# A change to a kernel

A Trainium2 kernel in raw Bass. Each change is traced through the code before it is run; then its result is given, and at the end why.

## The inputs

From the reference program:

~~~python
kernel_name = 'mk_flamingo_gated_d4_seqx_r8_5ed4c8'
~~~

The reference program's inputs, by name, type and shape:

~~~text
x: float32 [16, 128, 256]
ctx_2048: float32 [16, 128, 256]
g_xattn: float32 [4]
g_ffn: float32 [4]
L0_xattn_time_decay: float32 [256]
L0_xattn_time_first: float32 [256]
L0_ffn_input2: float32 [256, 256]
L0_ffn_scale: float32 []
L0_ffn_scale1: float32 []
L1_xattn_Wh: float32 [2, 128, 128]
L1_xattn_wg_w: float32 [256, 256]
L1_xattn_wo_w: float32 [256, 256]
L1_xattn_gn_gamma: float32 [256]
L1_xattn_gn_beta: float32 [256]
L1_ffn_gate_w: float32 [256, 32]
L1_ffn_wg: float32 [32, 256, 96]
L1_ffn_wu: float32 [32, 256, 96]
L1_ffn_wd: float32 [32, 96, 256]
L1_ffn_sg: float32 [256, 192]
L1_ffn_su: float32 [256, 192]
L1_ffn_sd: float32 [192, 256]
L2_ffn_gate_w: float32 [704, 256]
L2_ffn_up_w: float32 [704, 256]
L2_ffn_down_w: float32 [256, 704]
L2_ffn_gate_s: float32 [704]
L2_ffn_up_s: float32 [704]
L2_ffn_down_s: float32 [256]
L3_ffn_gate_w: float32 [1024, 256]
L3_ffn_gate_b: float32 [1024]
L3_ffn_val_w: float32 [1024, 256]
L3_ffn_val_b: float32 [1024]
L3_ffn_out_w: float32 [256, 1024]
L3_ffn_out_b: float32 [256]
~~~

## The kernel

This version passes the check below. Parts that the changes do not touch are left out, as marked.

~~~python
from contextlib import ExitStack
import concourse.bass as bass
from concourse import mybir
B, T, C = 16, 128, 256
P = 128
CH = C // P
GB = 4
NG = B // GB
W = GB * T
EPS = 1e-5
GN_EPS = 1e-3
F32 = mybir.dt.float32
F32R = mybir.dt.float32r
BF16 = mybir.dt.bfloat16
I32 = mybir.dt.int32
ALU = mybir.AluOpType
ACT = mybir.ActivationFunctionType
AX = mybir.AxisListType
class Steps:
    def __init__(self, eng, sem, base=0, guard=None):
        self.eng, self.sem, self.base, self.guard, self.n = eng, sem, base, guard, 0
    def on(self, ins):
        self.n += 1
        ins.then_inc(self.sem, 1)
    def __call__(self, ins):
        self.on(ins)
        self.eng.wait_ge(self.sem, self.base + self.n)
        if self.guard:
            self.eng.sem_inc(self.guard, 1)
class Phase:
    def __init__(self, nc, ctx, name):
        self.nc, self.ctx, self.name = nc, ctx, name
        self.sems = []
        ctx.callback(self.clear)
    def clear(self):
        nums = sorted(self.sems)
        while nums:
            n = 1
            while n < len(nums) and nums[n] == nums[0] + n:
                n += 1
            self.nc.gpsimd.sem_clear(range(nums[0], nums[0] + n))
            nums = nums[n:]
    def sem(self, name):
        s = self.ctx.enter_context(self.nc.semaphore(f"{self.name}_{name}"))
        self.sems.append(s.num)
        return s
    def sb(self, name, shape, dt=F32):
        return self.ctx.enter_context(self.nc.sbuf_tensor(f"{self.name}_{name}", shape, dt))
    def ps(self, name, shape, dt=F32):
        return self.ctx.enter_context(self.nc.psum_tensor(f"{self.name}_ps_{name}", shape, dt))
class Norm:
    GUESS = float(0x5F3759DF)
    def __init__(self, ph, stats, eps, scale=1.0):
        self.stats, self.eps, self.scale = stats, eps, scale
        self.mean = ph.sb("mean", [P, B])
        self.rstd = ph.sb("rstd", [P, B])
        self.t = ph.sb("norm_tmp", [P, 4, B])
        self.chain = ph.sem("norm_chain")
# ... lines 59 to 78 left out
    def apply(self, nc, out, x, b):
        return nc.vector.tensor_scalar(out, x[:, b], self.mean[:, bass.ds(b, 1)], self.rstd[:, bass.ds(b, 1)],
                                       ALU.subtract, ALU.mult)
# ... lines 82 to 90 left out
        def _(sp):
            sp.dma_start(g.x[:], a["x"].rearrange("b t c -> t b c")).then_inc(loaded, 16)
            sp.dma_start(gates_in[:], a["gates"]).then_inc(loaded, 16)
            sp.dma_start(g.ident[:], a["ident"]).then_inc(loaded, 16)
            sp.wait_ge(loaded, 48)
        @block.scalar
        def _(act):
            act.wait_ge(loaded, 48)
            nc.scalar.activation(g.gates[:], gates_in[:], ACT.Tanh).then_inc(tanh_done, 1)
        @block.vector
        def _(dve):
            dve.wait_ge(loaded, 48)
            nc.vector.tensor_copy(g.ident_bf[:], g.ident[:]).then_inc(bf_done, 1)
            with dve.Fori(0, B) as b:
                nc.vector.bn_stats(g.stats[:, b], g.x[:, b]).then_inc(stats, 1)
            dve.wait_ge(stats, B)
# ... lines 107 to 139 left out
    def column(t, k, lo, hi):
        return t[:, k].rearrange("p h (b t) -> p (h b) t", t=T)[:, :, lo:hi]
    with nc.Block() as block:
        @block.sync
        def _(sp):
            sp.dma_start(decay_in[:], a["decay"]).then_inc(decay_loaded, 16)
            for k in range(2):
                sp.dma_start(v[:, k], v_dram[k]).then_inc(v_loaded[k], 16)
            with sp.Fori(1, NG // 2) as j:
                for k in range(2):
                    sp.wait_ge(x_done, (2 * j + k - 1) * GB)
                    sp.dma_start(v[:, k], v_dram[2 * j + k]).then_inc(v_loaded[k], 16)
# ... lines 152 to 166 left out
        def _(pool):
            with pool.Fori(0, NG // 2) as j:
                for k in range(2):
                    pool.wait_ge(e_ready, 2 * j + k + 1)
                    pool.wait_ge(v_loaded[k], 16 * j + 16)
                    nc.gpsimd.tensor_tensor(e1v[:, k], e1[:, k], v[:, k], ALU.mult)
                    nc.gpsimd.tensor_tensor(e2v[:, k], e2[:, k], v[:, k], ALU.mult).then_inc(ev_ready, 1)
# ... lines 174 to 230 left out
EXPONENT_BITS = 0x7F800000
# ... lines 232 to 256 left out
    def round_e4m3(step, out, src, power):
        step(nc.vector.tensor_scalar(power.bitcast(I32), src.bitcast(I32), EXPONENT_BITS, None, ALU.bitwise_and))
        step(nc.vector.tensor_scalar(power, power, E4M3_LEAST, MAGIC_FP8, ALU.max, ALU.mult))
        step(nc.vector.tensor_tensor(src, src, power, ALU.add))
        return nc.vector.tensor_tensor(out, src, power, ALU.subtract)
    with nc.Block() as block:
        @block.sync
        def _(sp):
            sp.dma_start(w_in[:], a["fp8_w"]).then_inc(w_loaded, 16)
            sp.dma_start(scales[:], a["fp8_scales"]).then_inc(w_loaded, 16)
# ... lines 267 to 293 left out
        def _(act):
            with act.Fori(0, NG // 2) as j:
                for k in range(2):
                    act.wait_ge(qt_made, 2 * j + k + 1)
                    nc.scalar.copy(qt[:, k], psq[k][:]).then_inc(qt_ready, 1)
# ... lines 299 to 316 left out
RH = 2
# ... lines 318 to 351 left out
        def _(sp):
            sp.dma_start(wh[:], a["ret_wh"]).then_inc(w_loaded, 16)
            sp.dma_start(wg[:], a["ret_wg"]).then_inc(w_loaded, 16)
            sp.dma_start(mask[:], a["ret_mask"]).then_inc(w_loaded, 16)
            for k in range(2):
                sp.dma_start(ct[:, k], c_dram[k]).then_inc(c_loaded[k], 16)
            with sp.Fori(1, NG // 2) as j:
                for k in range(2):
                    sp.wait_ge(v_made, 2 * j + k - 1)
                    sp.dma_start(ct[:, k], c_dram[2 * j + k]).then_inc(c_loaded[k], 16)
# ... lines 362 to 380 left out
        def _(act):
            with act.Fori(0, NG) as n:
                act.wait_ge(xt_made, n + 1)
                nc.scalar.copy(xt[:], ps_a[:]).then_inc(xt_ready, 1)
                act.wait_ge(q_made, n + 1)
                nc.scalar.copy(qt[:], ps_b[:]).then_inc(q_ready, 1)
                act.wait_ge(w_made, n + 1)
                nc.scalar.activation(g.w[:, bass.ds(n * GB, GB)].rearrange("p b c -> p (b c)"),
                                     ps_c[:].rearrange("p a b -> p (a b)"), ACT.Relu).then_inc(w_ready, 1)
            act.wait_ge(w_ready, NG)
# ... lines 391 to 460 left out
    def over_batches(t):
        return t[:].rearrange("p (o c) -> p o c", o=1).to_broadcast([P, GB, C])
    with nc.Block() as block:
        @block.sync
        def _(sp):
            sp.dma_start(wo[:], a["ret_wo"]).then_inc(w_loaded, 16)
            sp.dma_start(gamma[:], a["ret_gamma"]).then_inc(w_loaded, 16)
            sp.dma_start(beta[:], a["ret_beta"]).then_inc(w_loaded, 16)
        @block.scalar
        def _(act):
            with act.Fori(0, NG // 2) as j:
                for k in range(2):
                    act.wait_ge(o_made, 2 * j + k + 1)
                    dst = o[:, bass.ds((2 * j + k) * GB, GB)].rearrange("p b (h c) -> p h b c", h=RH)
                    nc.scalar.copy(dst, pso[k][:]).then_inc(o_ready, 1)
            with act.Fori(0, NG // 2) as j:
                for k in range(2):
                    act.wait_ge(yt_made, 2 * j + k + 1)
                    nc.scalar.copy(yt[:, k], pso[k][:].rearrange("p h b c -> p h (b c)")).then_inc(yt_ready, 1)
# ... lines 480 to 534 left out
def retention_phase(nc, ctx, a, g):
    ph = Phase(nc, ctx, "keep")
    g.v = ph.sb("v", [P, B, C])
    g.w = ph.sb("w", [P, B, C])
    g.at = ph.sb("at", [P, RH, T])
    with ExitStack() as inner:
        retention_scores_phase(nc, inner, a, g)
    with ExitStack() as inner:
        retention_out_phase(nc, inner, a, g)
TOK = B * T
NE, TOP, FE, FS = 32, 6, 96, 192
CR = 2 * (NE + 1)
PADS = 8
# ... lines 548 to 582 left out
            def _(sp):
                sp.dma_start(gate_w[:], a["moe_gate_w"]).then_inc(w_loaded, 16)
# ... lines 585 to 643 left out
        def _(pool):
            with pool.Fori(0, NG // 2) as j:
                for k in range(2):
                    n = 2 * j + k
                    pool.wait_ge(high_ready, n + 1)
                    for h in range(CH):
                        nc.gpsimd.tensor_tensor(g.xl[:, h, bass.ds(n * W, W)], xt[:, k, h],
                                                g.xh[:, h, bass.ds(n * W, W)], ALU.subtract).then_inc(low_ready, 1)
            pool.wait_ge(low_ready, CH * NG)
# ... lines 653 to 678 left out
def gated_ffn(nc, ctx, a, g, name, groups, weights, gate, combine=None, scales=None):
# ... lines 680 to 698 left out
    silu_ready = ph.sem("silu_ready")
    prod_ready = ph.sem("prod_ready")
    hid_ready = ph.sem("hid_ready")
    hid_h_ready = ph.sem("hid_h_ready")
    hid_l_ready = ph.sem("hid_l_ready")
    down_done = ph.sem("down_done")
    x_done = ph.sem("x_done")
    stats_done = ph.sem("stats_done")
    chain = ph.sem("chain")
    tiles = sum(groups)
    if combine:
        sel_raw = ph.sb("sel_raw", [CR, most * P])
        sel = ph.sb("sel", [CR, tiles * P], F32R)
        psc = [ph.ps(f"c{i}", [P, W]) for i in range(2)]
        sel_chain = ph.sem("sel_chain")
    if scales:
        unit = ph.sb("unit", [P, 2, tiles])
        down_in = ph.sb("down_in", [P, C])
        down = ph.sb("down", [P, C])
        scaled = ph.sb("scaled", [P, GB, C])
    CHUNKS = TOK // W
    starts = [sum(groups[:i]) for i in range(len(groups))]
    counts = [CHUNKS * s for s in starts]
    with nc.Block() as block:
        @block.sync
        def _(sp):
            if scales:
                sp.dma_start(unit[:], a[scales[0]]).then_inc(small_loaded, 16)
                sp.dma_start(down_in[:], a[scales[1]]).then_inc(small_loaded, 16)
            for grp, n in enumerate(groups):
                if combine:
                    if grp:
                        sp.wait_ge(small_ready, grp)
                    sp.dma_start(sel_raw[:, 0:n * P], a[combine][:, starts[grp] * P:(starts[grp] + n) * P]).then_inc(
                        small_loaded, 16)
                if grp:
                    sp.wait_ge(low_ready, grp)
                sp.dma_start(raw[:, 0:n], a[weights][starts[grp]:starts[grp] + n].rearrange("n p w -> p n w")).then_inc(
                    loaded, 16)
        def split_high(act, grp):
            n = groups[grp]
            act.wait_ge(loaded, 16 * (grp + 1))
            if grp >= 2:
                act.wait_ge(down_done, 1 + counts[grp - 1])
            nc.scalar.copy(high[grp % 2][:, 0:n], raw[:, 0:n]).then_inc(high_ready, 1)
        def split_low(pool, grp):
            n = groups[grp]
            pool.wait_ge(high_ready, grp + 1)
            if grp >= 2:
                pool.wait_ge(down_done, 1 + counts[grp - 1])
            nc.gpsimd.tensor_tensor(low[grp % 2][:, 0:n], raw[:, 0:n], high[grp % 2][:, 0:n], ALU.subtract).then_inc(
                low_ready, 1)
        @block.scalar
        def _(act):
            split_high(act, 0)
            for grp, n in enumerate(groups):
                if grp + 1 < len(groups):
                    split_high(act, grp + 1)
                with act.Fori(0, CHUNKS) as c:
                    for t in range(n):
                        idx = counts[grp] + n * c + t
                        act.wait_ge(gu_made, idx + 1)
                        act.wait_ge(prod_ready, 1 + idx - 1 if t >= 2 else 1 + counts[grp] + n * c)
                        kw = {"scale": unit[:, 0, starts[grp] + t:starts[grp] + t + 1]} if scales else {}
                        nc.scalar.activation(silu[:, t % 2], psg[t % 2][:], ACT.Silu, **kw).then_inc(silu_ready, 1)
                        act.wait_ge(hid_ready, idx + 1)
                        act.wait_ge(down_done, 1 + idx - 2 if t >= 3 else 1 + counts[grp] + n * c)
                        nc.scalar.copy(hid_h[:, t % 3], hid[:, t % 2]).then_inc(hid_h_ready, 1)
        @block.gpsimd
        def _(pool):
            split_low(pool, 0)
            for grp, n in enumerate(groups):
                if grp + 1 < len(groups):
                    split_low(pool, grp + 1)
                with pool.Fori(0, CHUNKS) as c:
                    for t in range(n):
                        idx = counts[grp] + n * c + t
                        pool.wait_ge(hid_h_ready, idx + 1)
                        nc.gpsimd.tensor_tensor(hid_l[:, t % 3], hid[:, t % 2], hid_h[:, t % 3],
                                                ALU.subtract).then_inc(hid_l_ready, 1)
        @block.vector
        def _(dve):
            nc.vector.engine_nop().then_inc(prod_ready, 1)
            nc.vector.engine_nop().then_inc(x_done, 1)
            nc.vector.engine_nop().then_inc(hid_l_ready, 1)
            if scales:
                dve.wait_ge(small_loaded, 32)
                nc.vector.tensor_scalar(down[:], down_in[:], g.gates[:, gate:gate + 1], None, ALU.mult).then_inc(
                    small_ready, 1)
                dve.wait_ge(small_ready, 1)
            for grp, n in enumerate(groups):
                if combine:
                    dve.wait_ge(small_loaded, 16 * (grp + 1))
                    nc.vector.tensor_copy(sel[:, starts[grp] * P:(starts[grp] + n) * P], sel_raw[:, 0:n * P]).then_inc(
                        small_ready, 1)
                with dve.Fori(0, CHUNKS) as c:
                    for t in range(n):
                        idx = counts[grp] + n * c + t
                        dve.wait_ge(silu_ready, idx + 1)
                        dve.wait_ge(hid_l_ready, 1 + idx - 1 if t >= 2 else 1 + counts[grp] + n * c)
                        if combine:
                            nc.vector.tensor_tensor(prod[:, t % 2], silu[:, t % 2], psu[t % 2][:], ALU.mult).then_inc(
                                prod_ready, 1)
                            dve.wait_ge(prod_ready, 1 + idx + 1)
                            nc.vector.tensor_tensor(hid[:, t % 2], prod[:, t % 2], psc[t % 2][:], ALU.mult).then_inc(
                                hid_ready, 1)
                        else:
                            u = starts[grp] + t
                            nc.vector.scalar_tensor_tensor(hid[:, t % 2], psu[t % 2][:], unit[:, 1, u:u + 1],
                                                           silu[:, t % 2], ALU.mult, ALU.mult).then_inc(hid_ready, 1)
                            nc.vector.engine_nop().then_inc(prod_ready, 1)
                    dve.wait_ge(down_done, 1 + counts[grp] + n * c + n)
                    xs = g.x[:, bass.ds(c * GB, GB)]
                    ys = psy[:].rearrange("p (b c) -> p b c", c=C)
                    if scales:
                        wide = down[:].rearrange("p (o c) -> p o c", o=1).to_broadcast([P, GB, C])
                        nc.vector.tensor_tensor(scaled[:], ys, wide, ALU.mult).then_inc(chain, 1)
                        dve.wait_ge(chain, CHUNKS * grp + c + 1)
                        nc.vector.tensor_tensor(xs, scaled[:], xs, ALU.add).then_inc(x_done, 1)
                    else:
                        nc.vector.scalar_tensor_tensor(xs, ys, g.gates[:, gate:gate + 1], xs, ALU.mult,
                                                       ALU.add).then_inc(x_done, 1)
            dve.wait_ge(x_done, 1 + CHUNKS * len(groups))
            with dve.Fori(0, B) as b:
                nc.vector.bn_stats(g.stats[:, b], g.x[:, b]).then_inc(stats_done, 1)
            dve.wait_ge(stats_done, B)
        @block.tensor
        def _(pe):
            pe.sem_inc(down_done, 1)
            for grp, n in enumerate(groups):
                wh, wl = high[grp % 2], low[grp % 2]
                pe.wait_ge(low_ready, grp + 1)
                if combine:
                    pe.wait_ge(small_ready, grp + 1)
                def up(c, t):
                    idx = counts[grp] + n * c + t
                    if t >= 2:
                        pe.wait_ge(hid_ready, idx - 1)
                    elif not (grp == 0):
                        pe.wait_ge(hid_ready, counts[grp] + n * c)
                    else:
                        pe.wait_ge(prod_ready, 1 + counts[grp] + n * c)
                        pe.wait_ge(down_done, 1 + counts[grp] + n * c)
                    cols = bass.ds(c * W, W)
                    for dst, off in ((psg[t % 2], 0), (psu[t % 2], C)):
                        m = 0
                        for h in range(CH):
                            at = slice(off + h * P, off + (h + 1) * P)
                            for wt, xt in ((wh, g.xh), (wl, g.xh), (wh, g.xl)):
                                ins = nc.tensor.matmul(dst[:], wt[:, t, at], xt[:, h, cols], start=(m == 0),
                                                       stop=(m == 3 * CH - 1))
                                m += 1
                    if combine:
                        u = starts[grp] + t
                        ins = nc.tensor.matmul(psc[t % 2][:], sel[:, u * P:(u + 1) * P], g.cbt[:, cols], start=True,
                                               stop=True)
                    ins.then_inc(gu_made, 1)
                def down_product(c, t):
                    idx = counts[grp] + n * c + t
                    pe.wait_ge(hid_l_ready, 1 + idx + 1)
                    if t == 0:
                        pe.wait_ge(x_done, 1 + CHUNKS * grp + c)
                    for i in range(GB):
                        at = slice(i * T, (i + 1) * T)
                        for m, (ht, wt) in enumerate(((hid_h, wh), (hid_h, wl), (hid_l, wh))):
                            ins = nc.tensor.matmul(psy[:, i * C:(i + 1) * C], ht[:, t % 3, at], wt[:, t, 2 * C:3 * C],
                                                   start=(t == 0 and m == 0 and i % 2 == 0),
                                                   stop=(t == n - 1 and m == 2), skip_group_check=True)
                    ins.then_inc(down_done, 1)
                with pe.Fori(0, CHUNKS) as c:
                    for t in range(n + 2):
                        if t < n:
                            up(c, t)
                        if t >= 2:
                            down_product(c, t - 2)
def experts_phase(nc, ctx, a, g):
    ph = Phase(nc, ctx, "exp")
    g.xh = ph.sb("xh", [P, CH, TOK], F32R)
    g.xl = ph.sb("xl", [P, CH, TOK], F32R)
    g.cbt = ph.sb("cbt", [CR, TOK], F32R)
    with ExitStack() as inner:
        split_norm(nc, inner, a, g, "router", True)
    with ExitStack() as inner:
        gated_ffn(nc, inner, a, g, "moe", [6, 6, 6, 4, 4], "moe_w", 5, combine="moe_sel")
def swiglu_phase(nc, ctx, a, g):
    ph = Phase(nc, ctx, "swi")
    g.xh = ph.sb("xh", [P, CH, TOK], F32R)
    g.xl = ph.sb("xl", [P, CH, TOK], F32R)
    with ExitStack() as inner:
        split_norm(nc, inner, a, g, "swi_norm", False)
    with ExitStack() as inner:
        gated_ffn(nc, inner, a, g, "ffn", [6], "swi_w", 6, scales=("swi_unit", "swi_down"))
HT = 8
BLK = 32
NBLK = P // BLK
NGRP = T // BLK
MAXROW = 3 * HT
SB = C // BLK
VC = NBLK * HT + NBLK
NS = 2 * NGRP
ON_VECTOR = (1, 4, 6)
def wait(eng, sem, value):
    if not isinstance(value, int) or value > 0:
        eng.wait_ge(sem, value)
def pipeline(eng, first, last, count, behind, ahead, body):
    lo = behind + (behind + first) % 2
    rounds = (count - ahead - lo) // 2
    for b in range(first, lo):
        body(b, b % 2)
    with eng.Fori(0, rounds) as j:
        for i in range(2):
            body(2 * j + (lo + i), (lo + i) % 2)
    for b in range(lo + 2 * rounds, last + 1):
        body(b, b % 2)
def within(b):
    return not isinstance(b, int) or 0 <= b < B
def channel_attention_phase(nc, ctx, a, g):
    ph = Phase(nc, ctx, "ca")
    norm = Norm(ph, g.stats, EPS)
    rstd_s = ph.sb("rstd_s", [P, B])
    sel_raw = ph.sb("sel_raw", [P, 2, NGRP, P])
    sel = ph.sb("sel", [P, 2, NGRP, P], F32R)
    spread = ph.sb("spread", [P, 2, C], F32R)
    pick = ph.sb("pick", [P, 2])
    jmask = ph.sb("jmask", [P, NBLK])
    kin = ph.sb("kin", [P, 2, NGRP, C])
    khi = ph.sb("khi", [P, NGRP, C], F32R)
    kst = ph.sb("kst", [P, NGRP, C], F32R)
    kbd = [ph.sb(f"kbd{i}", [P, NGRP, SB, NBLK, BLK], F32R) for i in range(2)]
    vin = ph.sb("vin", [P, 2, SB * NGRP, HT])
    vparts = ph.sb("vparts", [P, 2, SB * NGRP, HT], F32R)
    vbd = [ph.sb(f"vbd{i}", [P, SB * NGRP, 2, VC], F32R) for i in range(2)]
    q = ph.sb("q", [P, C])
    qh = ph.sb("qh", [P, C], F32R)
    ql = ph.sb("ql", [P, C], F32R)
    qs = [ph.sb(f"qs{i}", [P, NGRP, C], F32R) for i in range(2)]
    qs_max = [ph.sb(f"qs_max{i}", [P, NGRP, C], F32R) for i in range(2)]
    neg_max = ph.sb("neg_max", [P, 2, NGRP, NBLK, BLK], F32R)
    prob = ph.sb("prob", [P, 4, 4 * C])
    prob_h = ph.sb("prob_h", [P, 4, 4 * C], F32R)
    prob_l = ph.sb("prob_l", [P, 4, 4 * C], F32R)
    osb = ph.sb("osb", [2 * VC, NGRP, C])
    rec = ph.sb("rec", [P, 2, NGRP, NBLK, 1])
    vals = ph.sb("vals", [P, 2, NGRP, NBLK, HT])
    at = ph.sb("at", [P, 2, NGRP, NBLK, HT])
    psq = ph.ps("q", [P, 2, 2 * C])
    psm = ph.ps("m", [P, 4 * C])
    pss = ph.ps("s", [P, 4 * C])
    pso = ph.ps("o", [P, NGRP, C])
    const_loaded = ph.sem("const_loaded")
    k_loaded = [ph.sem(f"k_loaded{i}") for i in range(2)]
    setup = ph.sem("setup")
    const_ready = ph.sem("const_ready")
    passed = ph.sem("passed")
    pool_chain = ph.sem("pool_chain")
    chain = ph.sem("chain")
    khi_ready = ph.sem("khi_ready")
    kst_ready = ph.sem("kst_ready")
    kbd_ready = ph.sem("kbd_ready")
    v_ready = ph.sem("v_ready")
    q_ready = ph.sem("q_ready")
    qs_made = ph.sem("qs_made")
    qs_ready = ph.sem("qs_ready")
    smax_made = ph.sem("smax_made")
    max_done = ph.sem("max_done")
    rows_made = ph.sem("rows_made")
    qm_ready = ph.sem("qm_ready")
    s_made = ph.sem("s_made")
    prob_ready = ph.sem("prob_ready")
    high_ready = ph.sem("high_ready")
    low_ready = {True: ph.sem("low_by_vector"), False: ph.sem("low_by_pool")}
    av_done = ph.sem("av_done")
    o_ready = ph.sem("o_ready")
    ot_made = ph.sem("ot_made")
    at_ready = ph.sem("at_ready")
    xt_made = ph.sem("xt_made")
    x_done = ph.sem("x_done")
    NPOOL = 2 + 2 * NBLK
    NDVE = 9
    BUFS = 4
    LAG = 3
    def wait_low(eng, b, n):
        if n < 0:
            b, n = b - 1, n + NS
        if within(b):
            mine = n in ON_VECTOR
            same = [t for t in range(NS) if (t in ON_VECTOR) == mine]
            eng.wait_ge(low_ready[mine], len(same) * b + same.index(n) + 1)
    def take_low(eng, engine, b, n):
        mine = n in ON_VECTOR
        eng.wait_ge(high_ready, NS * b + n + 1)
        wait(eng, av_done, NS * b + n + 1 - BUFS)
        engine.tensor_tensor(prob_l[:, n % BUFS], prob[:, n % BUFS], prob_h[:, n % BUFS],
                             ALU.subtract).then_inc(low_ready[mine], 1)
    with nc.Block() as block:
        @block.sync
        def _(sp):
            sp.dma_start(sel_raw[:], a["ca_sel"]).then_inc(const_loaded, 16)
            sp.dma_start(pick[:], a["ca_pick"]).then_inc(const_loaded, 16)
            sp.dma_start(jmask[:], a["ca_jmask"]).then_inc(const_loaded, 16)
            def load(b, k):
                sp.dma_start(kin[:, k], a["ca_k"][b]).then_inc(k_loaded[k], 16)
                sp.dma_start(vin[:, k], a["ca_v"][b]).then_inc(k_loaded[k], 16)
            for k in range(2):
                load(k, k)
            with sp.Fori(1, B // 2) as j:
                for k in range(2):
                    sp.wait_ge(kst_ready, 2 * j + k - 1)
                    sp.wait_ge(v_ready, 2 * j + k - 1)
                    load(2 * j + k, k)
        @block.gpsimd
        def _(pool):
            pool.wait_ge(const_loaded, 48)
            pool.wait_ge(const_ready, 1)
            def body(b, k):
                step = Steps(pool, pool_chain, NPOOL * (b + 2), guard=passed)
                def loaded(n, i):
                    pool.wait_ge(k_loaded[i], 16 * (n - i) + 32)
                if within(b + 2):
                    loaded(b + 2, k)
                    wait(pool, kst_ready, b + 2)
                    pool.sem_inc(passed, 1)
                    nc.gpsimd.tensor_scalar(khi[:], kin[:, k], pick[:, 1:2], 1.0, ALU.mult, ALU.mult).then_inc(
                        khi_ready, 1)
                def block_k(grp):
                    if within(b + 2):
                        wait(pool, s_made, NS * b + 2 * grp + 2)
                        pool.wait_ge(kst_ready, b + 3)
                        pool.sem_inc(passed, 1)
                        src = kst[:, grp].rearrange("p (s e) -> p s e", e=BLK)
                        for m in range(NBLK):
                            ins = nc.gpsimd.tensor_scalar(kbd[k][:, grp, :, m], src, jmask[:, m:m + 1], 1.0, ALU.mult,
                                                          ALU.mult)
                        ins.then_inc(kbd_ready, 1)
                def block_v():
                    if within(b + 1):
                        i = (k + 1) % 2
                        loaded(b + 1, i)
                        pool.sem_inc(passed, 1)
                        step(nc.gpsimd.tensor_scalar(vparts[:, 0], vin[:, i], 1.0, 0.0, ALU.mult, ALU.add))
                        step(nc.gpsimd.tensor_tensor(vparts[:, 1], vin[:, i], vparts[:, 0], ALU.subtract))
                        wait(pool, av_done, NS * (b - 1) + NS)
                        pool.sem_inc(passed, 1)
                        for t in range(2):
                            for m in range(NBLK):
                                rows = slice(BLK * m, BLK * (m + 1))
                                step(nc.gpsimd.tensor_scalar(vbd[i][rows, :, t, HT * m:HT * (m + 1)],
                                                             vparts[rows, t], 1.0, 0.0, ALU.mult, ALU.add))
                        pool.sem_inc(v_ready, 1)
                for n in range(NS):
                    if within(b) and n not in ON_VECTOR:
                        take_low(pool, nc.gpsimd, b, n)
                    if n == 2:
                        block_v()
                    if n % 2:
                        block_k(n // 2)
                if step.n < NPOOL:
                    pool.sem_inc(pool_chain, NPOOL - step.n)
            pipeline(pool, -2, B, B, 1, 2, body)
        @block.vector
        def _(dve):
            norm.on_vector(nc, dve)
            step = Steps(dve, setup)
            step(nc.vector.tensor_scalar(rstd_s[:], norm.rstd[:], float(HT) ** -0.5, None, ALU.mult))
            dve.wait_ge(const_loaded, 48)
            step(nc.vector.tensor_copy(sel[:], sel_raw[:]))
            step(nc.vector.memset(spread[:].bitcast(F32), 0.0))
            for h in range(2):
                step(nc.vector.tensor_copy(spread[:, h, h * P:(h + 1) * P], g.ident[:]))
            step(nc.vector.memset(neg_max[:].bitcast(F32), 0.0))
            for i in range(2):
                step(nc.vector.memset(vbd[i][:].bitcast(F32), 0.0))
                for m in range(NBLK):
                    col = NBLK * HT + m
                    step(nc.vector.memset(vbd[i][BLK * m:BLK * (m + 1), :, 0, col:col + 1].bitcast(F32), 1.0))
            nc.vector.engine_nop().then_inc(const_ready, 1)
            def body(b, k):
                step = Steps(dve, chain, NDVE * (b + 2))
                other = (k + 1) % 2
                def maximum(n):
                    grp, half = n // 2, n % 2
                    dve.wait_ge(smax_made, NS * (b + 1) + n + 1)
                    view = psm[:].rearrange("p (s m e) -> p m s e", m=NBLK, e=BLK)
                    nc.vector.tensor_reduce(neg_max[:, half, grp, :, MAXROW:MAXROW + 1], view, AX.XY, ALU.max,
                                            negate=True).then_inc(max_done, 1)
                def add_max(batch, i, pair):
                    dve.wait_ge(rows_made, 2 * batch + pair + 1)
                    grps = slice(2 * pair, 2 * pair + 2)
                    nc.vector.tensor_tensor(qs_max[i][:, grps].rearrange("p g c -> p (g c)"), psq[:, pair],
                                            qs[i][:, grps].rearrange("p g c -> p (g c)"),
                                            ALU.add).then_inc(qm_ready, 1)
                def stack_k():
                    dve.wait_ge(khi_ready, b + 3)
                    wait(dve, kbd_ready, NGRP * (b + 2))
                    nc.vector.scalar_tensor_tensor(kst[:], kin[:, k], pick[:, 0:1], khi[:], ALU.mult,
                                                   ALU.add).then_inc(kst_ready, 1)
                def make_q():
                    n = b + 2
                    step(nc.vector.tensor_scalar(q[:], g.x[:, n], norm.mean[:, bass.ds(n, 1)],
                                                 rstd_s[:, bass.ds(n, 1)], ALU.subtract, ALU.mult))
                    wait(dve, qs_made, b + 2)
                    step(nc.vector.tensor_copy(qh[:], q[:]))
                    nc.vector.tensor_tensor(ql[:], q[:], qh[:], ALU.subtract).then_inc(q_ready, 1)
# ... lines 1102 to 1122 left out
                def residual():
                    n = b - 1
                    dve.wait_ge(xt_made, b)
                    nc.vector.scalar_tensor_tensor(g.x[:, n], psq[:, 1, 0:C], g.gates[:, 2:3], g.x[:, n], ALU.mult,
                                                   ALU.add).then_inc(x_done, 1)
                for n in range(NS):
# ... lines 1129 to 1132 left out
                    if n == 1 and within(b + 2):
                        stack_k()
                    if within(b) and n - 1 in ON_VECTOR:
                        take_low(dve, nc.vector, b, n - 1)
                    if n == 3 and within(b + 2):
# ... lines 1138 to 1154 left out
                def evacuate(pair):
                    act.wait_ge(av_done, NS * (b - 1) + 4 * pair + 4)
                    if not isinstance(b, int) or b >= 2:
                        act.wait_ge(ot_made, b - 1)
                    nc.scalar.copy(osb[:, 2 * pair:2 * pair + 2], pso[0:2 * VC, 2 * pair:2 * pair + 2]).then_inc(
                        o_ready, 1)
# ... lines 1161 to 1181 left out
                def stack_q():
                    pe.wait_ge(q_ready, b + 3)
                    wait(pe, qm_ready, 2 * (b + 1) + 1)
                    wait(pe, x_done, b)
                    for grp in range(NGRP):
                        dst = psq[:, grp // 2, (grp % 2) * C:(grp % 2 + 1) * C]
                        nc.tensor.matmul(dst, sel[:, 0, grp], qh[:], start=True, stop=False)
                        ins = nc.tensor.matmul(dst, sel[:, 1, grp], ql[:], start=False, stop=True)
                    ins.then_inc(qs_made, 1)
                def max_rows(batch, pair):
                    pe.wait_ge(max_done, NS * batch + 4 * pair + 4)
                    for grp in (2 * pair, 2 * pair + 1):
                        dst = psq[:, pair, (grp % 2) * C:(grp % 2 + 1) * C]
                        for half in range(2):
                            ins = nc.tensor.matmul(dst, neg_max[:, half, grp].rearrange("p m e -> p (m e)"),
                                                   spread[:, half], start=(half == 0), stop=(half == 1))
                    ins.then_inc(rows_made, 1)
                def scores(n):
                    grp, quarter = n // 2, n % 2
                    if n % 4 == 0:
                        pe.wait_ge(qm_ready, 2 * b + n // 4 + 1)
                    wait(pe, prob_ready, NS * b + n)
                    for s in range(4):
                        lhs = kbd[k][:, grp, 4 * quarter + s].rearrange("p m e -> p (m e)")
                        ins = nc.tensor.matmul(pss[:, s * C:(s + 1) * C], lhs, qs_max[k][:, grp], start=True,
                                               stop=True)
                    ins.then_inc(s_made, 1)
# ... lines 1209 to 1221 left out
                def scores_for_max(n):
                    grp, half = n // 2, n % 2
                    if n == 0:
                        pe.wait_ge(qs_ready, b + 2)
                    if half == 0:
                        pe.wait_ge(kbd_ready, NGRP * (b + 1) + grp + 1)
                    wait(pe, max_done, NS * (b + 1) + n)
                    for s in range(2):
                        rhs = kbd[other][:, grp, 4 * s:4 * s + 4].rearrange("p s m e -> p (s m e)")
                        ins = nc.tensor.matmul(psm[:, s * 2 * C:(s + 1) * 2 * C],
                                               qs[other][:, grp, half * P:(half + 1) * P], rhs, start=True, stop=True)
                    ins.then_inc(smax_made, 1)
                def transpose_sums():
                    pe.wait_ge(o_ready, 2 * b)
                    pe.wait_ge(qm_ready, 2 * b + 2) if within(b) else pe.wait_ge(qm_ready, 2 * B)
                    pe.sem_inc(passed, 1)
                    for half in range(2):
                        for grp in range(NGRP):
                            ins = nc.tensor.transpose(psq[:, half, grp * 2 * VC:(grp + 1) * 2 * VC],
                                                      osb[:, grp, half * P:(half + 1) * P],
                                                      g.ident[0:2 * VC, 0:2 * VC])
                    ins.then_inc(ot_made, 1)
                def transpose_result():
                    pe.wait_ge(at_ready, b)
                    for half in range(2):
                        ins = nc.tensor.transpose(psq[:, 1, half * P:(half + 1) * P],
                                                  at[:, half].rearrange("p g m c -> p (g m c)"), g.ident[:])
                    ins.then_inc(xt_made, 1)
# ... lines 1250 to 1271 left out
HEADS = 16
HC = C // HEADS
HH = P // HC
def causal_attention_phase(nc, ctx, a, g):
# ... lines 1276 to 1320 left out
    NPOOL = HH + 2
    NDVE = 4
    AHEAD = 3
# ... lines 1324 to 1329 left out
            def load(b, k):
                sp.dma_start(kin[:, k], k_dram[b]).then_inc(kv_loaded[k], 16)
                sp.dma_start(vin[:, k], a["ctx"][b]).then_inc(kv_loaded[k], 16)
# ... lines 1333 to 1443 left out
HID = 4 * C
HB = HID // P
MAGIC_ROUND = 1.5 * 2.0 ** 23
def bit_phase(nc, ctx, a, g):
# ... lines 1448 to 1497 left out
    NDVE = 17
    with nc.Block() as block:
        @block.sync
        def _(sp):
            for n in range(3):
                if n == 2:
                    sp.wait_ge(w_free, 1)
                sp.dma_start(w_in[n % 2][:], a[names[n]]).then_inc(w_loaded[n % 2], 16)
            for n, name in enumerate(("bit_gate_b", "bit_val_b")):
                sp.dma_start(bias[n][:], a[name]).then_inc(b_loaded, 16)
            sp.dma_start(out_bias[:], a["bit_out_b"]).then_inc(b_loaded, 16)
            with sp.Fori(0, B) as b:
                sp.wait_ge(x_ready, b + 1)
                sp.dma_start(g.out[b], g.x[:, b]).then_inc(stored, 16)
            sp.wait_ge(stored, 16 * B)
        def scale_of(step, n):
            step(nc.vector.tensor_scalar(gw[:, n:n + 1], ps_y[:, n:n + 1], 1.0 / (HID * C), 1e-5, ALU.mult, ALU.max))
            step(nc.vector.reciprocal(gw_inv[:, n:n + 1], gw[:, n:n + 1]))
            step(nc.vector.tensor_scalar(gw_row[:, n:n + 1], gw[:, n:n + 1], 1.0 / 127.0, None, ALU.mult))
# ... lines 1517 to 1534 left out
            def quantise(step, src, tmp, dst, n, k):
                m, inv, scale = (sx[:, k, 4 * n + i:4 * n + i + 1] for i in range(3))
                step(nc.vector.tensor_reduce(m, src, AX.X, ALU.max, apply_absolute_value=True))
                step(nc.vector.tensor_scalar(m, m, 1e-5, None, ALU.max))
                step(nc.vector.reciprocal(inv, m))
                step(nc.vector.tensor_scalar(inv, inv, 127.0, None, ALU.mult))
                step(nc.vector.tensor_scalar(tmp, src, inv, MAGIC_ROUND, ALU.mult, ALU.add))
                return nc.vector.tensor_scalar(dst, tmp, MAGIC_ROUND, 127.0, ALU.subtract, ALU.min)
# ... lines 1543 to 1616 left out
def down(nc, pe, first, k, h_ready, ht_ready, ht_made, y_made, ps_t, ps_y, qh, qht, out_w, g, x_ready):
    b = first + k
    pe.wait_ge(h_ready, b + 1)
    for i in range(HB):
        ins = nc.tensor.transpose(ps_t[:, i], qh[:, k, i * P:(i + 1) * P], g.ident_bf[:])
    ins.then_inc(ht_made, 1)
    pe.wait_ge(ht_ready, b + 1)
    if k:
        pe.wait_ge(x_ready, b)
    for i in range(HB):
        ins = nc.tensor.matmul(ps_y[:], qht[:, k, i], out_w[:, i], start=(i == 0), stop=(i == HB - 1))
    ins.then_inc(y_made, 1)
def store_phase(nc, ctx, a, g):
    ph = Phase(nc, ctx, "store")
    stored = ph.sem("stored")
    with nc.Block() as block:
        @block.sync
        def _(sp):
            sp.dma_start(g.out.rearrange("b t c -> t b c"), g.x[:]).then_inc(stored, 16)
            sp.wait_ge(stored, 16)
class Shared:
    pass
LAST_OF_SUBLAYER = ("wkv_phase", "fp8_phase", "retention_phase", "experts_phase", "channel_attention_phase",
                    "swiglu_phase", "causal_attention_phase", "bit_phase")
PHASES = [load_phase, wkv_phase, fp8_phase, retention_phase, experts_phase, channel_attention_phase, swiglu_phase,
# ... lines 1642 to 1657 left out
    def rows(v):
        return np.ascontiguousarray(np.broadcast_to(np.asarray(v).reshape(1, -1), (P, np.asarray(v).size)))
    def halves(v):
        return np.ascontiguousarray(np.asarray(v).reshape(CH, P).T)
# ... lines 1662 to 1667 left out
    def contraction(m):
        m = np.asarray(m)
        return np.ascontiguousarray(m.reshape(-1, P, m.shape[1]).transpose(1, 0, 2))
# ... lines 1671 to 1683 left out
    def gated(gate, up, down, tiles):
        out = np.zeros((tiles, P, 3 * C), np.float32)
        for n, m in enumerate((gate, up)):
            wide = np.zeros((C, tiles * P), np.float32)
            wide[:, :m.shape[1]] = m
            out[:, :, n * C:(n + 1) * C] = wide.reshape(CH, P, tiles, P).transpose(2, 1, 0, 3).reshape(tiles, P, C)
        tall = np.zeros((tiles * P, C), np.float32)
        tall[:down.shape[0]] = down
        out[:, :, 2 * C:] = tall.reshape(tiles, P, C)
        return out
    def side_by_side(experts, shared):
        return np.concatenate([np.transpose(np.asarray(experts), (1, 0, 2)).reshape(C, NE * FE), np.asarray(shared)], 1)
# ... lines 1696 to 1741 left out
def kernel(**inputs):
    import numpy as np
    from concourse import bacc
    from concourse.bass_utils import run_bass_kernel_spmd
    nc = bacc.Bacc("TRN2", target_bir_lowering=False, num_devices=1)
    arrays = {f"in_{name}": value for name, value in lay_out(**inputs).items()}
    a = {name[3:]: nc.dram_tensor(name, v.shape, mybir.dt.from_np(v.dtype), kind="ExternalInput").ap()
         for name, v in arrays.items()}
    out = nc.dram_tensor("out_0", (B, T, C), F32, kind="ExternalOutput").ap()
    program(nc, a, out)
    r = run_bass_kernel_spmd(nc, [arrays], core_ids=[0])
    return np.asarray(r.results[0]["out_0"])
~~~

## The check

Each version is built for the chip and then run in the instruction-level simulator with its race detector on. The run must end, and the outputs must be finite and agree with the reference within bounds. A version can fail by a data race, a semaphore race, a deadlock, NaN or inf, wrong values, a read of memory that it has not written, or a refusal by the build. The simulator fills memory that was never written with NaN and refuses most reads of bytes that still belong to an earlier tile.

## Change 1, to the kernel above

~~~diff
--- before.py
+++ after.py
@@ -896,7 +896,7 @@
 SB = C // BLK
 VC = NBLK * HT + NBLK
 NS = 2 * NGRP
-ON_VECTOR = (1, 4, 6)
+ON_VECTOR = (0, 2, 4, 6)
 def wait(eng, sem, value):
     if not isinstance(value, int) or value > 0:
         eng.wait_ge(sem, value)
~~~

### Trace

1. The only hunk changes `ON_VECTOR` from `(1, 4, 6)` to `(0, 2, 4, 6)`. It affects `wait_low`, `take_low`, the pool loop's `n not in ON_VECTOR` and the vector loop's `n - 1 in ON_VECTOR`. It touches `prob`, `prob_h`, `prob_l`, `high_ready`, `av_done` and both `low_ready` semaphores. Tile shapes stay.

2. Is every tile still taken exactly once? NS = 2*NGRP = 8. The vector body meets `n - 1 in ON_VECTOR` at n = 1, 3, 5, 7 and takes 0, 2, 4, 6. At n=0 the value is -1, which is not in the tuple. Pool takes 1, 3, 5, 7. That is eight tiles, none doubled. A tile 7 on the vector engine would have been lost, but it stays on pool.

3. Do the counts follow? `eng.wait_ge(low_ready[mine], len(same) * b + same.index(n) + 1)` has len 4 for both classes.
   - b=0: tile 0 gives vector 1, tile 2 gives 2, tile 6 gives 4; tile 1 gives pool 1, tile 7 gives 4.
   - b=7: tile 2 gives vector 30; the increments up to and including its own number 28+2.
   - b=15: tiles 6 and 7 give 64 on their own semaphores, equal to the totals.
   - Negative n: `b - 1, n + NS` maps -4 to tile 4 of the previous batch, value 4(b-1)+3.
   
   Each semaphore has one producer engine, so its count identifies the tile.

4. Buffer reuse: `wait(eng, av_done, NS * b + n + 1 - BUFS)`. For b=0, n=0 the value is -3 and n=2 gives -1, both skipped on unused slots. For b=2, n=0 it is 13, so tile 4 of batch 1 (the thirteenth product) has finished reading slot 0. For b=15, n=2 it is 119, tile 6 of batch 14, slot 2. Slots 0 and 2 are now vector's and slots 1 and 3 pool's. The product that ended consumed the previous write as well, so write-after-write is covered.

5. Could `prob` be overwritten during a vector read? The activation's slot waits are in the omitted part of `body`, so they cannot be quoted. The printed helper `wait_low` derives semaphore and count from the tuple, including wraparound. Nothing printed hard-codes the old split.

6. Pool deadlock? In body b, pool makes `khi`, takes tile 1, then `block_k(0)` waits `s_made` 8b+2 and `kst_ready` b+3. Vector runs `stack_k()` at n=1 before `take_low` of tile 0, so `kst_ready` does not depend on the new take. `stack_k` needs `khi_ready` b+3, issued at the head of pool's body, and `kbd_ready` 4(b+2), completed in pool's previous body. No loop closes here.

7. `block_v` at n=2 waits `av_done` 8(b-1)+8, the last product of b-1. Its low part, tile 7, was taken by pool in the previous body, and tile 6 by vector at n=7 there. Pool formerly took tiles 0 and 2 around this point; their removal takes away only their `high_ready` and `av_done` waits. `block_k` and `block_v` carry their own waits and `passed` increments.

8. Can the vector queue stall on tile 0? It needs `high_ready` 8b+1, hence scores(0), whose `qm_ready` 2b+1 is batch b's pair 0. `stack_q` waits `2 * (b + 1) + 1`, which suggests that pair is added one body ahead; the calls are left out. The existing pattern is taking tile n-1 at step n, and LAG = 3 suggests the product follows at step n+2. Tiles 0 and 2 at steps 1 and 3 have the distance tiles 1, 4 and 6 had. `scores_for_max` waits `max_done` NS*(b+1)+n, so if `maximum(n)` runs at step n, the tensor queue already needs vector progress beyond the added takes. The exact interleaving is unseen.

9. First and last trips: pool's `pipeline(pool, -2, B, B, 1, 2, body)` gives lo=2, six rounds, and a tail of 14, 15, 16. `within(b)` suppresses takes at -2, -1 and 16, so 16 batches give 64 increments each. `NPOOL` and `NDVE` count `Steps`; `take_low` uses none, so padding is unchanged.

10. Is the operation legal on vector? `prob`, `prob_h` and `prob_l` are SBUF tensors starting at partition 0, and that engine already ran this subtraction. The Trainium skill's VectorE page ties a hang to two SBUF inputs starting in different quadrants; these share one. Contention over the shared port costs time only.

11. No fault was found. The riskiest new access is vector's write of `prob_l[:, 0]` for tile 0, closed by `wait(eng, av_done, NS * b + n + 1 - BUFS)` and consumed under the recomputed `wait_low` count. The remaining risk is a queue cycle through omitted lines. The forecast is a pass.

Verdict before the run: it passes the check (chance of passing: 88 in 100).

### Result

The version passed the check.

## Why change 1 passed

A near version deadlocked:

~~~text
DeadlockException: Deadlock detected!
simulate(): machine quiescent with 23 timeline(s) still parked — deadlock:
  core 0 I-4451: parked on SemWait { wait: SyncWait { sync_type: semaphore, id: 214, ant_name: Some("ca_av_done"), wait_mode: sem_ge_imm, wait_value: Some(8), wait_reg: None }, receive_overhead_ns: 8 }
  core 0 I-4975: parked on SemWait { wait: SyncWait { sync_type: semaphore, id: 205, ant_name: Some("ca_smax_made"), wait_mode: sem_ge_imm, wait_value: Some(19), wait_reg: None }, receive_overhead_ns: 7 }
[cut]
~~~

From that version to this one:

~~~diff
--- before.py
+++ after.py
@@ -897,5 +897,5 @@
 VC = NBLK * HT + NBLK
 NS = 2 * NGRP
-ON_VECTOR = (1, 3, 4, 6, 7)
+ON_VECTOR = (0, 2, 4, 6)
 def wait(eng, sem, value):
     if not isinstance(value, int) or value > 0:
~~~

The risk is a tile that nobody takes. Pool takes `n not in ON_VECTOR`. The vector loop takes tile n-1 at step n under `n - 1 in ON_VECTOR`, so with n from 0 to 7 it reaches tiles 0 to 6 only. The code itself sets this rule: tile 7 must stay out of the tuple. With `(0, 2, 4, 6)` vector takes four tiles, pool takes 1, 3, 5, 7, and `len(same) * b + same.index(n) + 1` matches both counts.

The near version's `(1, 3, 4, 6, 7)` names tile 7, so pool skips it and vector never reaches it. Batch 0 then gives `low_ready[True]` 4 increments, while the wait for its tile 7 asks for 5. The eighth product never runs, and `av_done` cannot reach 8.

The first parked wait asks for that 8. It is likely pool's `block_v` or scalar's `evacuate(1)`, both at b=1; the message names no engine. Of the takes in batch 1 only tile 3 would ask for 8, and vector, which owns it there, does not reach that step if it is parked in `maximum(2)`. The other fits `maximum(2)` at b=1: 8*2+2+1 = 19. Vector sits there, likely because the tensor queue is held at the missing low part. The tensor wait itself is cut from the message and its call is left out.

On a chip. No chip run of this version is shown, and a pass in the simulator leaves that open.

The trace in hindsight. The forecast was right. Step 2 decided it: it enumerated the takes of both engines and noted that "A tile 7 on the vector engine would have been lost", which is the near version's fault. Steps 3 and 4 recount correctly: 30 for b=7 tile 2, 64 at the end, 13 and 119 for `av_done`. Steps 7 and 9 also hold. 

Step 5 rested on the omitted activation waits, and step 8 guessed the product's place from `LAG = 3` and the unseen interleaving. The clean simulator run settles both doubts for the simulator, including a queue cycle through left-out lines.

To carry over. When work is redistributed between two engines by a membership tuple, list the indices each loop can actually reach, including an offset such as n-1, and check that every item is taken once and that the wait counts use the same split.
